# A change to a kernel

A Trainium2 kernel in raw Bass. Each change is traced through the code before it is run; then its result is given, and at the end why.

## The inputs

From the reference program:

~~~python
kernel_name = 'mk_pixart_seq_d2_seqx_r2_33bc91'
~~~

The reference program's inputs, by name, type and shape:

~~~text
x: float32 [8, 512, 512]
ctx_1024: float32 [8, 77, 512]
cond_1024: float32 [8, 512]
L0_xcond_Wq: float32 [512, 512]
L0_xcond_bq: float32 [512]
L0_xcond_Wkv: float32 [512, 1024]
L0_xcond_bkv: float32 [1024]
L0_xcond_Wp: float32 [512, 512]
L0_xcond_bp: float32 [512]
L0_xcond_Wss_q: float32 [512, 1024]
L0_xcond_bss_q: float32 [1024]
L0_xcond_Wss_kv: float32 [512, 1024]
L0_xcond_bss_kv: float32 [1024]
L1_xcond_W_mod: float32 [512, 3072]
L1_xcond_b_mod: float32 [3072]
L1_xcond_W_qkv: float32 [512, 1536]
L1_xcond_b_qkv: float32 [1536]
L1_xcond_W_proj: float32 [512, 512]
L1_xcond_b_proj: float32 [512]
L1_xcond_W_qc: float32 [512, 512]
L1_xcond_b_qc: float32 [512]
L1_xcond_W_kvc: float32 [512, 1024]
L1_xcond_b_kvc: float32 [1024]
L1_xcond_W_cproj: float32 [512, 512]
L1_xcond_b_cproj: float32 [512]
L1_xcond_W_mlp1: float32 [512, 2048]
L1_xcond_b_mlp1: float32 [2048]
L1_xcond_W_mlp2: float32 [2048, 512]
L1_xcond_b_mlp2: float32 [512]
~~~

## The kernel

This version passes the check below. Parts that the changes do not touch are left out, as marked.

~~~python
from contextlib import ExitStack
from dataclasses import dataclass
from concourse import mybir
F32 = mybir.dt.float32
F32R = mybir.dt.float32r
ALU = mybir.AluOpType
ACT = mybir.ActivationFunctionType
AX_X = mybir.AxisListType.X
P = 128
B, N, D = 8, 512, 512
S = 77
NH, HD = 16, 32
GH = P // HD
G = NH // GH
# ... lines 15 to 19 left out
ST = 3 * HD
ST_MAX = ST + 2
# ... lines 22 to 47 left out
        self.sem, self.base, self.by = sem, base, by
# ... lines 49 to 60 left out
    def wait_ge(self, sem, value):
        if self.passed.get(id(sem), 0) < value:
            self.passed[id(sem)] = value
            self.e.wait_ge(sem, value)
class Turns:
    def __init__(self, banks, free):
        self.banks, self.free, self.given, self.of, self.before = list(banks), free, 0, {}, {}
# ... lines 68 to 70 left out
        before, self.free[bk], self.of[key] = self.free.get(bk), freed_at, bk
        self.before[key] = before
        return bk, before
def braid(*generators):
    left = [g for g in generators if g is not None]
    while left:
        for g in list(left):
            if next(g, StopIteration) is StopIteration:
                left.remove(g)
        if left:
            yield
def weave(*generators):
    for _ in braid(*generators):
        pass
def after(steps, generator):
    for _ in range(steps):
        yield
    yield from generator
def some(steps, generator):
    for _ in range(steps):
        next(generator, None)
        yield
# ... lines 93 to 101 left out
def nothing(*_):
    return None
def raw(ap):
    return ap.bitcast(F32)
class Program:
    def __init__(self, nc, a, out, ctx):
# ... lines 108 to 116 left out
        self.ones = self.at("ones", [P, HD], SMALL + 512)
# ... lines 118 to 127 left out
        self.parts = [tuple(self.at(f"x_{p}{i}", [P, KC, N], at + j * 8 * KB, F32R) for j, p in enumerate(("hi", "lo")))
# ... lines 129 to 143 left out
    def at(self, name, shape, offset, dt=F32):
# ... lines 145 to 149 left out
    def ring(self, *banks):
        return Turns(banks, self.banks_free)
# ... lines 152 to 154 left out
        done = Done(self.sems[name], self.totals[name], by)
        self.totals[name] += n * by
        return done
    def slots(self, name, ring, n, dmas=1):
        return SlotsDone([self.count(f"dma_{name}{i}", len(range(i, n, ring)), 16 * dmas) for i in range(ring)])
# ... lines 160 to 162 left out
class Weights:
    AHEAD = 3
# ... lines 165 to 182 left out
    def stage(self, e, sp, p):
        if p >= len(self.pieces):
            return
        w, (c0, c1), (n0, n1), _, _, _ = self.pieces[p]
        if p >= 4:
            sp.wait_ge(*self.hi(p - 4))
            sp.wait_ge(*self.lo(p - 4))
        e.dma_start(self.view(p), w[c0 * P:c1 * P, n0:n1].rearrange("(c p) n -> p c n", p=P)).then_inc(self.staged.sem(p), 16)
# ... lines 191 to 193 left out
        for done in freed_at:
            act.wait_ge(*done)
        e.copy(hi, self.view(p)).then_inc(self.hi.sem, 1)
    def split_lo(self, e, dve, p):
        _, _, _, hi, lo, _ = self.pieces[p]
        dve.wait_ge(*self.staged(p))
        dve.wait_ge(*self.hi(p))
        e.tensor_tensor(lo, self.view(p), raw(hi), ALU.subtract).then_inc(self.lo.sem, 1)
class Norm:
    STEPS, HEAD = 1 + NT + 1 + NT + KC, 1 + NT + 1 + NT
    def __init__(self, k, source, source_ready, eps, mods, mods_ready, buffers, rings, first=1):
        self.k, self.source, self.source_ready, self.eps, self.mods, self.mods_ready = k, source, source_ready, eps, mods, mods_ready
# ... lines 206 to 211 left out
        self.wide = k.count("scalar_norm_float32", B * KC if mods else 0)
        self.hi, self.lo = k.count("scalar_norm_hi", B * KC), k.count("vector_norm_lo", B * KC)
    def parts(self, b):
        return self.k.parts[b % self.buffers]
    def ring(self, b):
        return self.rings[b >= self.first]
# ... lines 218 to 228 left out
    def vector(self, e, dve, b):
        k = self.k
        xn, stats, mean_var, rstd = k.norm_x, k.norm_stats, k.norm_mean_var, k.norm_rstd
        yield
        dve.wait_ge(*self.loaded(b))
        for t in range(NT):
            e.bn_stats(stats[:, t, :], xn[:, t, :]).then_inc(self.stats.sem, 1)
            yield
        dve.wait_ge(*self.stats(b * NT + NT - 1))
        for t in range(NT):
            e.bn_aggr(mean_var[:, t, :], stats[:, t, :]).then_inc(self.aggregated.sem, 1)
        yield
        dve.wait_ge(*self.aggregated(b * NT + NT - 1))
        dve.wait_ge(*self.rstd(2 * b + 1))
        for t in range(NT):
            e.tensor_scalar(xn[:, t, :], xn[:, t, :], mean_var[:, t, 0:1], rstd[:, t:t + 1],
                            ALU.subtract, ALU.mult).then_inc(self.normed.sem, 1)
            yield
        xh, xl = self.parts(b)
        for c in range(KC):
            i = b * KC + c
            dve.wait_ge(*self.hi(i))
            wide = k.wides[k.wide_turns.of[self, i]][:] if self.mods else k.bank[:, self.ring(b).of[self, i], :]
            e.tensor_tensor(xl[:, c, :], wide, raw(xh[:, c, :]), ALU.subtract).then_inc(self.lo.sem, 1)
            yield
    def gpsimd(self, e, pool, b):
        k = self.k
        for _ in range(1 + NT):
            yield
        pool.wait_ge(*self.aggregated(b * NT + NT - 1))
        e.tensor_scalar(k.norm_rstd[:], k.norm_mean_var[:, :, 1], self.eps, None, ALU.add).then_inc(self.rstd.sem, 1)
        pool.wait_ge(*self.rstd(2 * b))
        e.tensor_tensor(k.norm_rstd[:], k.norm_rstd[:], k.minus_half[:], ALU.pow).then_inc(self.rstd.sem, 1)
        for _ in range(1 + NT + KC):
            yield
    def tensor(self, e, pe, b):
# ... lines 265 to 267 left out
        for c in range(KC):
            i = b * KC + c
            pe.wait_ge(*self.normed(b * NT + NT - 1))
            bk, before = self.ring(b).take((self, i), self.wide(i) if self.mods else self.lo(i))
# ... lines 272 to 277 left out
    def scalar(self, e, act, b, *parts_free):
# ... lines 279 to 281 left out
        xh, _ = self.parts(b)
        for done in parts_free:
            act.wait_ge(*done)
        if self.mods and b == 0:
            act.wait_ge(*self.mods_ready)
        for c in range(KC):
            i = b * KC + c
            bank = k.bank[:, self.ring(b).of[self, i], :]
            act.wait_ge(*self.turned(i))
            if self.mods:
                sc, sh = (MODS.index(m) for m in self.mods)
# ... lines 293 to 302 left out
def three_products(pairs):
    return [(l, r) for lh, ll, rh, rl in pairs for l, r in ((lh, rh), (lh, rl), (ll, rh))]
def product(e, out_ap, pairs, chunk_ready=None, at_once=3):
    terms = three_products(pairs)
# ... lines 307 to 320 left out
class PrepareSteps:
    begin: object = nothing
    silu: object = nothing
    bias: object = idle(1)
    modulation: object = idle(3)
    gates: object = nothing
    split: object = nothing
    statistics: object = nothing
    turn: object = idle(1 + TT + KC)
    modulate: object = idle(KC)
    parts: object = idle(KC)
    keys: object = idle(2 * G)
    values: object = idle(TT)
class Prepare:
    def __init__(self, k, w):
# ... lines 336 to 359 left out
        self.results, self.late_results, self.chains = k.ring(0, 1, 2, 3), k.ring(0, 1), k.ring(6, 7)
        self.place()
    def place(self):
        k, at = self.k, self.k.at
        self.xc = at("prepare_context_rows", [P, TT, D], A_AT)
        self.parts = k.pair("prepare_context", [P, KC, CT], A_AT + 10 * KB, A_AT + 10 * KB + 4 * CT * KC)
# ... lines 366 to 410 left out
    def run(self, s, following):
        def splits(l, first, n):
            for i in range(first, first + n):
                s.split(self.piece_at[l] + i)
                yield
        def modulations(*sources):
            for i in sources:
                yield from s.modulation(i)
        s.begin()
        s.statistics()
        s.silu()
# ... lines 422 to 429 stand in the diff
    def late(self, s):
        for i in range(EARLY, len(SOURCES)):
            yield from s.modulation(i)
        s.gates()
    def sync(self, e, sp):
        k = self.k
        def load_modulation(i):
            if i >= 2:
# ... lines 438 to 442 left out
        def begin():
# ... lines 444 to 448 left out
            for p in range(Weights.AHEAD + 1):
                self.w.stage(e, sp, p)
# ... lines 451 to 464 left out
        def split(p):
            if p:
                self.w.stage(e, sp, p + Weights.AHEAD)
        def keys(j):
            yield from self.store_keys(e, sp, j) if j else idle(2 * G)()
        def values(j):
            yield from self.store_values(e, sp, j) if j else idle(TT)()
        return PrepareSteps(begin, modulation=modulation, split=split, keys=keys, values=values)
    def store_keys(self, e, q, j):
        k, l = self.k, 1 - j
        for g in range(G):
            for h in range(2):
# ... lines 477 to 479 left out
                e.dma_start(k.k_ctx[l][:, g * P:(g + 1) * P, h * HALF:(h + 1) * HALF].rearrange("s p t -> p s t"),
                            raw(self.kst[(2 * g + h) % 4][:])).then_inc(self.k_stored[j].sem(2 * g + h), 16)
# ... lines 482 to 489 left out
    def gpsimd(self, e, pool):
        k = self.k
        def begin():
            e.memset(k.ident[:], 0.0).then_inc(self.consts.sem, 1)
            e.memset(k.ones[:], 1.0).then_inc(self.consts.sem, 1)
            e.memset(k.minus_half[:], -0.5).then_inc(self.consts.sem, 1)
            pool.wait_ge(*self.consts(2))
            e.affine_select(out=k.ident[:], in_=k.ident[:], compare_op=ALU.not_equal, fill=1.0, base=0,
                            pattern=[[-1, P]], channel_multiplier=1).then_inc(self.consts.sem, 1)
        def gates():
            pool.wait_ge(*self.gates_copied(0))
            for w in range(4):
                e.dma_start(k.gate_rows[w // 2, w % 2].rearrange("b (c n) -> c b n", n=P),
                            self.gate_turned[w * KC * B:(w + 1) * KC * B, :]).then_inc(self.gates_out.sem, 16)
        def turn(j):
            l = 1 - j
            pool.wait_ge(*self.s_aggr(TT - 1))
            if j:
                pool.wait_ge(*self.s_normed(TT - 1))
            for w, (r, t0, t1) in enumerate(((P, 0, FULL), (CT - FULL * P, FULL, TT))):
                e.tensor_scalar(self.rstd[0:r, t0:t1], self.mean_var[0:r, t0:t1, 1], (1e-5, 1e-6)[l], None,
                                ALU.add).then_inc(self.s_rstd.sem, 1)
                pool.wait_ge(*self.s_rstd(4 * j + 2 * w))
                e.tensor_tensor(self.rstd[0:r, t0:t1], self.rstd[0:r, t0:t1], k.minus_half[0:r, 0:t1 - t0],
                                ALU.pow).then_inc(self.s_rstd.sem, 1)
            for _ in range(1 + TT + KC):
                yield
        def keys(j):
            yield from idle(2 * G)() if j else self.store_keys(e, pool, j)
        def values(j):
            yield from idle(TT)() if j else self.store_values(e, pool, j)
        return PrepareSteps(begin, gates=gates, turn=turn, keys=keys, values=values)
    def vector(self, e, dve):
# ... lines 523 to 585 left out
        def parts(j):
            xh, xl = self.parts
            for c in range(KC):
                dve.wait_ge(*self.t_hi(j * KC + c))
                e.tensor_tensor(xl[:, c, :], self.xT[j][:, c, :], raw(xh[:, c, :]), ALU.subtract).then_inc(self.t_lo.sem, 1)
                yield
        def keys(j):
            bcol = BIAS_AT[("L0_bkv", "L1_b_kvc")[1 - j]]
            for w in range(2 * G):
                i, col = j * 2 * G + w, bcol + w // 2
                tile, before = self.key_slot(j, w)
                dve.wait_ge(*self.k_hi(i))
                dve.wait_ge(*self.bias_copied(0))
                if before:
                    dve.wait_ge(*before)
                e.scalar_tensor_tensor(tile[:, 1, :], k.bank[:, self.results.of["key", i], 0:HALF], k.bias_cols[:, col:col + 1],
                                       raw(tile[:, 0, :]), ALU.add, ALU.subtract).then_inc(self.k_lo.sem, 1)
                yield
# ... lines 604 to 615 left out
        return PrepareSteps(begin, silu, modulation=modulation, split=lambda p: self.w.split_lo(e, dve, p), statistics=statistics,
                            turn=turn, modulate=modulate, parts=parts, keys=keys, values=values)
# ... lines 618 to 621 left out
    def tensor(self, e, pe):
# ... lines 623 to 635 left out
        def modulation(i):
            ring = self.mod_ring(i)
            bk, before = ring.take(("mod", i), self.mod_copied(i))
# ... lines 639 to 648 left out
            bk, before = ring.take(("mod turned", i), self.mod_made(i))
# ... lines 650 to 678 left out
        def keys(j):
            l = 1 - j
            (xh, xl), (wh, wl) = self.parts, self.w_keys[l]
            for g in range(G):
                pe.wait_ge(*self.w.ready(self.piece_at[l] + g))
                for h in range(2):
                    i = j * 2 * G + 2 * g + h
                    bk, before = self.results.take(("key", i), self.k_lo(i))
                    if before:
                        pe.wait_ge(*before)
                    cols, f = slice(h * HALF, (h + 1) * HALF), slice(g * P, (g + 1) * P)
                    whole(product(e, k.bank[:, bk, 0:HALF], [(wh[:, c, f], wl[:, c, f], xh[:, c, cols], xl[:, c, cols])
                                                             for c in range(KC)],
                                  lambda c: pe.wait_ge(*self.t_lo(j * KC + c)))).then_inc(self.kp.sem, 1)
                    yield
        def values(j):
            l = 1 - j
            (xh, xl), (wh, wl) = self.parts, self.w_values[l]
# ... lines 697 to 706 left out
        return PrepareSteps(begin, bias=bias, modulation=modulation, gates=gates, turn=turn, keys=keys, values=values)
    def scalar(self, e, act):
# ... lines 709 to 736 left out
        def parts(j):
            xh, _ = self.parts
            if j:
                act.wait_ge(*self.vp(TT - 1))
            for c in range(KC):
                act.wait_ge(*(self.modulated(2 * c + 1) if j else self.t_wide(2 * c + 1)))
                e.copy(xh[:, c, :], self.xT[j][:, c, :]).then_inc(self.t_hi.sem, 1)
                yield
        def keys(j):
            bcol = BIAS_AT[("L0_bkv", "L1_b_kvc")[1 - j]]
            act.wait_ge(*self.bias_copied(0))
            for w in range(2 * G):
                i, col = j * 2 * G + w, bcol + w // 2
                act.wait_ge(*self.kp(i))
                tile, before = self.key_slot(j, w)
                if before:
                    act.wait_ge(*before)
                e.activation(tile[:, 0, :], k.bank[:, self.results.of["key", i], 0:HALF], ACT.Identity,
                             bias=k.bias_cols[:, col:col + 1], scale=1.0).then_inc(self.k_hi.sem, 1)
                yield
        return PrepareSteps(begin, bias=bias, modulation=modulation, gates=gates, split=lambda p: self.w.split_hi(e, act, p), turn=turn,
                            parts=parts, keys=keys)
# ... lines 759 to 764 stand in the diff
    load_base: object = nothing
    add_base: object = nothing
    fetch: object = idle(1)
    turn: object = idle(Norm.STEPS)
    query: object = idle(4)
    maxima: object = idle(NT)
    max_rows: object = idle(1)
    attend: object = idle(GH)
    finish: object = idle(6)
    project: object = idle(4 * NT)
    values: object = nothing
class CrossAttention:
    LEAD, MAX, ROWS = 4, 3, 2
    HEADS_KEPT = 6
    def __init__(self, k, w, name, layer, ahead, tail, first_banks, first_turns, x_in, x_ready, x_out, eps, mods, mods_ready, wq, bq, wp, bp, at):
        self.k, self.w, self.name, self.layer, self.ahead, self.tail = k, w, name, layer, ahead, tail
# ... lines 781 to 787 stand in the diff
        self.k_loaded, self.v_loaded = k.slots("key_stack", 2, B, 3), k.slots("values", 2, B)
        self.d_loaded = k.slots("key_diagonals", 2, B, 2 * GH)
        self.q_product = c("tensor_queries", n)
        self.q_hi, self.q_lo = c("scalar_queries_hi", n), c("vector_queries_lo", n)
        self.q_stored, self.q_stacked = k.slots("query_store", 2, n), k.slots("query_stack", 4, n, 3)
        self.smax, self.negmax = c("tensor_scores_for_max", n * NT), c("vector_negated_maxima", n * NT)
        self.rows_turned = c("tensor_turned_maxima", n)
        self.row_hi, self.row_lo = c("scalar_max_row_hi", n), c("vector_max_row_lo", n)
        self.rows_put = k.slots("max_rows", 4, n, 2)
        self.score, self.exp = c("tensor_scores_by_key", n * GH), c("scalar_exponentials", n * GH)
        self.av, self.summed = c("tensor_value_sums", n), c("tensor_exponential_sums", n)
        self.heads_copied, self.heads_hi = c("scalar_heads_float32", n), c("scalar_heads_hi", n)
# ... lines 800 to 803 left out
        self.based, self.projected = c("pool_residual_bases", B * NT), c("tensor_projections", B * NT)
        self.added = c("vector_residuals", B * NT)
        self.place()
    def place(self):
        k, at, name = self.k, self.at, self.name
        self.q = [k.at(f"{name}_query_stack{i}", [ST_MAX, GH, N], s_at(o), F32R) for i, o in enumerate(at["q"])]
        self.keys = [k.at(f"{name}_key_stack{i}", [ST_MAX, NH, S], o, F32R) for i, o in enumerate(at["keys"])]
# ... lines 811 to 817 left out
    def set_freed(self, parts, q, keys, diagonals, v, bias, p, o, wide, rows, x, context, negated=()):
        self.freed_parts, self.freed_q, self.freed_p, self.freed_v, self.freed_bias = parts, q, p, v, bias
        self.freed_keys, self.freed_diagonals = keys, diagonals
# ... lines 821 to 834 left out
    def run(self, s, following, beside=None):
        turning = {}
        def quarter(n):
# ... lines 838 to 840 left out
            if g == 0:
                turning[b] = s.turn(b)
                return some(1, turning[b])
            if g == 1:
                return some(NT + 1, turning[b])
            if g == 2:
                return after(1, some(NT, turning[b]))
            return after(1 if n >= self.LEAD else 2, turning[b]) if g == 3 else None
        def splits():
            if self.layer:
                s.load_diagonals(0)
            for m in range(G):
                s.split(self.wq_at + m)
                yield
        def base(b):
            s.load_base(b)
            yield
# ... lines 858 to 863 stand in the diff
        weave(s.fetch(0))
        weave(s.fetch(1))
# ... lines 866 to 871 stand in the diff
        s.load_diagonals(1)
        for n, (b, g) in enumerate(SEQ):
# ... lines 874 to 879 stand in the diff
            side = []
            if g == 1 and b > 0:
                projecting = s.project(b - 1)
            if g > 0 and b > 0:
                tiles = (0, 0, 2, 2)[g]
                part = some(tiles * 4, projecting)
                side += [part] * tiles
            if g == 0 and b > 0:
                side.append(after(1, base(b - 1)))
            if g == 0 and b > 0 and beside:
                side.append(after(1, some(3, beside)))
# ... lines 891 to 894 left out
            if n >= LAST - len(self.ahead):
                side.append(some(self.ahead[n - LAST], following))
            yield from braid(quarter(m) if m < LAST and g == 0 else None, s.attend(n), asking, asking if g >= 2 else None,
# ... lines 898 to 901 left out
            if g == 0 and b + 1 < B:
                s.load_values(b + 1)
            if g == 1 and b > 0:
                s.add_base(b - 1)
            if n == LAST - G:
                s.load_base(B - 1)
            if n == LAST - 2:
                s.add_base(B - 1)
        s.values(LAST - 1)
        yield from s.finish(LAST - 1)
        yield from some(self.tail, following)
        yield from s.project(B - 1)
    def sync(self, e, sp):
        k = self.k
        k_src, v_src = k.k_ctx[self.layer], k.v_ctx[self.layer]
        q_parts = k.q_parts[self.name]
        def load_keys(b):
            if b == 0:
                for done in self.context_stored[0]:
                    sp.wait_ge(*done)
            if b < 2:
                for done in self.freed_keys[b]:
                    sp.wait_ge(*done)
            else:
                sp.wait_ge(*self.score(((b - 2) * G + G - 1) * GH + GH - 1))
            src = k_src[:, :, b * S:(b + 1) * S].rearrange("s (h p) t -> s p h t", p=HD)
            for r, s in ((0, 0), (1, 0), (2, 1)):
                e.dma_start(raw(self.keys[b % 2][r * HD:(r + 1) * HD, :, :]), src[s]).then_inc(self.k_loaded.sem(b), 16)
        def load_diagonals(b):
# ... lines 931 to 933 left out
            if b < 2:
                sp.wait_ge(*self.diagonal_zeros(b))
# ... lines 936 to 938 left out
            for h in range(GH):
                for s in range(2):
                    e.dma_start(raw(self.diagonals[b % 2][h * HD:(h + 1) * HD, :, s, h * S:(h + 1) * S]), src[h, :, :, s]).then_inc(
                        self.d_loaded.sem(b), 16)
        def load_values(b):
# ... lines 944 to 951 left out
        def load_base(b):
# ... lines 953 to 960 left out
            e.dma_start(self.rows(b)[:], self.x_in[b].rearrange("(t p) d -> p t d", p=P)).then_inc(self.x_loaded.sem(b), 16)
        def query(n):
# ... lines 963 to 967 left out
            e.dma_start(q_parts[b, g].rearrange("s f t -> f s t"), raw(k.outs[n % 2][:])).then_inc(self.q_stored.sem(n), 16)
            yield
        def fetch(n):
# ... lines 971 to 977 left out
            for r, s in enumerate((0, 1, 0)):
                e.dma_start(raw(self.q[n % 4][r * HD:(r + 1) * HD, :, :]), q_parts[b, g, s].rearrange(
                    "(h p) t -> p h t", p=HD)).then_inc(self.q_stacked.sem(n), 16)
            yield
        def max_rows(n):
            sp.wait_ge(*self.row_hi(n))
            sp.wait_ge(*self.row_lo(n))
            for w in range(2):
                e.dma_start(raw(self.q[n % 4][ST + w:ST + w + 1].rearrange("a h (t q) -> a (h t) q", q=P)),
                            raw(k.mr[n % 2][:, w, :])).then_inc(self.rows_put.sem(n), 16)
            yield
        def project(b):
            for _ in range(4 * NT - 1):
                yield
# ... lines 992 to 998 stand in the diff
        k = self.k
        def add_base(b):
            pool.wait_ge(*self.x_loaded(b))
            pool.wait_ge(*self.bias_loaded(0))
            rows = self.rows(b)
            for t in range(NT):
                e.tensor_tensor(rows[:, t, :], rows[:, t, :], self.bias_tile[:], ALU.add).then_inc(self.based.sem, 1)
        def load_diagonals(b):
            if b < 2:
                for done in self.freed_diagonals[b]:
                    pool.wait_ge(*done)
                e.memset(raw(self.diagonals[b][:]), 0.0).then_inc(self.diagonal_zeros.sem, 1)
        return ContextSteps(load_diagonals=load_diagonals, add_base=add_base,
# ... lines 1012 to 1022 stand in the diff
            for _ in range(3):
                yield
            out = k.outs[n % 2]
            dve.wait_ge(*self.q_hi(n))
            e.scalar_tensor_tensor(out[:, 1, :], k.bank[:, self.query_ring(n).of["query", n], :], k.bias_cols[:, col:col + 1],
                                   raw(out[:, 0, :]), ALU.add, ALU.subtract).then_inc(self.q_lo.sem, 1)
            yield
        def maxima(n):
# ... lines 1031 to 1043 left out
        def max_rows(n):
            bk = self.max_banks.of["rows", n]
            dve.wait_ge(*self.row_hi(n))
            e.tensor_tensor(k.mr[n % 2][:, 1, :], k.bank[0:GH * NT, bk, 0:P], raw(k.mr[n % 2][:, 0, :]),
                            ALU.subtract).then_inc(self.row_lo.sem, 1)
            yield
        def finish(n):
# ... lines 1051 to 1053 left out
            e.transpose(k.turned[:], k.bank[:, self.pairs.of["sums", n], :]).then_inc(self.sums_turned.sem, 1)
# ... lines 1055 to 1070 left out
            e.tensor_tensor(o[:, 1, :], w[:], raw(o[:, 0, :]), ALU.subtract).then_inc(self.heads_lo.sem, 1)
        def project(b):
            for t in range(NT):
                i = b * NT + t
                for _ in range(3):
                    yield
                bk = self.products.of["project", i]
                dve.wait_ge(*self.projected(i))
                dve.wait_ge(*self.based(i))
# ... lines 1080 to 1086 stand in the diff
        k = self.k
        (qh, ql), (ph, pl) = self.w_q, self.w_p
        def query(n):
            b, g = SEQ[n]
            xh, xl = self.norm.parts(b)
            bk, before = self.query_ring(n).take(("query", n), self.q_lo(n))
            if before:
                pe.wait_ge(*before)
            pe.wait_ge(*self.w.ready(self.wq_at + g))
            f = slice(g * P, (g + 1) * P)
            mm = yield from product(e, k.bank[:, bk, :], [(qh[:, c, f], ql[:, c, f], xh[:, c, :], xl[:, c, :]) for c in range(KC)],
                                    self.norm.chunk(pe, b))
# ... lines 1099 to 1120 left out
        def attend(n):
# ... lines 1122 to 1125 left out
            pe.wait_ge(*self.key_ones(min(b, 1)))
            for h in range(GH):
# ... lines 1128 to 1131 left out
                e.matmul(k.bank[0:S, bk, :], self.keys[b % 2][0:ST_MAX, g * GH + h, :], self.q[n % 4][0:ST_MAX, h, :],
# ... lines 1133 to 1136 left out
        def values(n):
            b, g = SEQ[n]
            bk, before = self.pairs.take(("heads", n), self.heads_copied(n))
# ... lines 1140 to 1147 left out
            bk, before = self.pairs.take(("sums", n), self.sums_turned(n))
            if before:
                pe.wait_ge(*before)
            for h in range(GH):
                mm = e.matmul(k.bank[h * HD:(h + 1) * HD, bk, :], k.ones[0:S, :], self.p[:, (n * GH + h) % self.HEADS_KEPT, :],
                              start=True, stop=True)
            mm.then_inc(self.summed.sem, 1)
        def project(b):
            for t in range(NT):
# ... lines 1157 to 1163 left out
                mm = yield from product(e, k.bank[:, bk, :], [(o[c][:, 0, r], o[c][:, 1, r], ph[:, c, :], pl[:, c, :]) for c in range(KC)])
                mm.then_inc(self.projected.sem, 1)
                yield
        return ContextSteps(turn=lambda b: self.norm.tensor(e, pe, b), query=query, maxima=maxima, max_rows=max_rows,
                            attend=attend, project=project, values=values)
    def scalar(self, e, act):
        k = self.k
        def turn(b):
            return self.norm.scalar(e, act, b, *((self.q_product(b * G - 1),) if b else self.freed_parts))
# ... lines 1173 to 1208 left out
        def finish(n):
# ... lines 1210 to 1217 left out
            e.copy(k.o_wide[n % 2][:], k.bank[:, self.pairs.of["heads", n], :]).then_inc(self.heads_copied.sem, 1)
# ... lines 1219 to 1228 left out
        return ContextSteps(split=lambda p: self.w.split_hi(e, act, p), turn=turn, query=query, max_rows=max_rows,
                            attend=attend, finish=finish)
@dataclass
class QkvSteps:
    begin: object = nothing
    split: object = nothing
    turn: object = idle(Norm.STEPS)
    product: object = nothing
    value: object = nothing
class Qkv:
    STEPS_AT = {0: 1, 2: 2, 3: 2, 4: 1, 5: 2, 6: 2, 7: 1}
    def __init__(self, k, w, x_in, x_ready, mods_ready):
        self.k, self.w = k, w
        self.proj, self.turns = k.ring(5, 0, 1), k.ring(6, 7)
        self.norm = Norm(k, x_in, x_ready, 1e-6, ("a_scale", "a_shift"), mods_ready, 2, (k.ring(2, 3), self.turns))
# ... lines 1244 to 1259 left out
    def set_freed(self, parts, v, bias, third_out):
        self.freed_parts, self.freed_v, self.freed_bias, self.freed_third = parts, v, bias, third_out
    def run(self, s, following):
        s.begin()
        def splits():
            for m in range(G):
                s.split(self.w_at + m)
                yield
        yield from braid(s.turn(0), after(Norm.HEAD, splits()))
        for b in range(B):
            turning = s.turn(b + 1) if b + 1 < B else iter(())
            for m in range(2 * G):
                if b == 0:
                    s.split(self.w_at + G + m)
# ... lines 1274 to 1276 left out
                if b >= B - 3:
                    weave(some(2 if b == B - 1 else 1, following))
                elif b == B - 4 and m == G:
                    next(following)
                yield
            for t in range(NT):
                s.value(b, t)
                next(turning, None)
                if b >= B - 3:
                    weave(some(2 if b == B - 1 else 1, following))
                yield
            weave(turning)
            if B - 6 < b < B - 3:
                next(following)
    def sync(self, e, sp):
# ... lines 1292 to 1296 left out
        def product(b, m):
# ... lines 1298 to 1301 left out
            e.dma_start(dst[b, m % G].rearrange("s f t -> f s t"), raw(k.outs[self.slot(i)][:])).then_inc(self.stored.sem(i), 16)
# ... lines 1303 to 1306 left out
        return QkvSteps(begin, lambda p: self.w.stage(e, sp, p + Weights.AHEAD), lambda b: self.norm.sync(e, sp, b), product, value)
    def gpsimd(self, e, pool):
        return QkvSteps(turn=lambda b: self.norm.gpsimd(e, pool, b))
    def vector(self, e, dve):
        k = self.k
        def product(b, m):
            i, col = b * 2 * G + m, BIAS_AT["L1_b_qkv"] + m
            o = k.outs[self.slot(i)]
            dve.wait_ge(*self.hi(i))
            e.scalar_tensor_tensor(o[:, 1, :], k.bank[:, self.proj.of["qk", i], :], k.bias_cols[:, col:col + 1],
                                   raw(o[:, 0, :]), ALU.add, ALU.subtract).then_inc(self.lo.sem, 1)
        def value(b, t):
            i = b * NT + t
            dve.wait_ge(*self.v_product(i))
            dve.wait_ge(*self.bias_loaded(0))
            if i >= 3:
                dve.wait_ge(*self.v_stored(i - 3))
            else:
                for done in self.freed_v:
                    dve.wait_ge(*done)
            e.tensor_tensor(self.v[i % 3][:], k.bank[:, self.proj.of["value", i], :], self.bias_tile[:],
                            ALU.add).then_inc(self.v_added.sem, 1)
        return QkvSteps(split=lambda p: self.w.split_lo(e, dve, p), turn=lambda b: self.norm.vector(e, dve, b),
                        product=product, value=value)
    def tensor(self, e, pe):
        k = self.k
        def qk(b, m):
            i, f = b * 2 * G + m, slice((m % G) * P, (m % G + 1) * P)
            (wh, wl), (xh, xl) = self.w_qkv[m // G], self.norm.parts(b)
# ... lines 1336 to 1339 left out
            whole(product(e, k.bank[:, bk, :], [(wh[:, c, f], wl[:, c, f], xh[:, c, :], xl[:, c, :]) for c in range(KC)],
                          self.norm.chunk(pe, b))).then_inc(self.product.sem, 1)
        def value(b, t):
            i, r = b * NT + t, slice(t * P, (t + 1) * P)
            (wh, wl), (xh, xl) = self.w_qkv[2], self.norm.parts(b)
# ... lines 1345 to 1350 left out
        return QkvSteps(turn=lambda b: self.norm.tensor(e, pe, b), product=qk, value=value)
    def scalar(self, e, act):
        k = self.k
        def turn(b):
            return self.norm.scalar(e, act, b, *((self.v_product((b - 1) * NT - 1),) if b >= 2 else self.freed_parts[b]))
# ... lines 1356 to 1367 left out
        return QkvSteps(split=lambda p: self.w.split_hi(e, act, p), turn=turn, product=product)
@dataclass
class SelfSteps:
    split: object = nothing
    fetch: object = nothing
    load_values: object = nothing
    load_base: object = nothing
    add_base: object = nothing
# ... lines 1376 to 1380 left out
    values: object = nothing
    sum_pair: object = nothing
class SelfAttention:
    FETCH, MAX, ROWS = 3, 2, 1
    AHEAD = (1, 5, 4, 8, 6)
    def __init__(self, k, w, x_in, x_out, wp):
        self.k, self.w, self.x_in, self.x_out, self.wp = k, w, x_in, x_out, wp
        n, c = LAST, k.count
        self.key_ones = c("vector_self_key_ones", 4)
# ... lines 1390 to 1404 left out
        self.based, self.projected = c("pool_residual_bases", B * NT), c("tensor_projections", B * NT)
        self.gated, self.added = c("vector_gated_rows", B * NT), c("pool_residuals", B * NT)
        self.scores, self.max_banks, self.products, self.last_products = k.ring(0, 1), k.ring(2, 3, 4), k.ring(5), k.ring(0, 1)
        self.heads, self.sums = k.ring(6), k.ring(7)
        self.q = [k.at(f"self_query_stack{i}", [ST_MAX, GH, N], s_at(at), F32R) for i, at in enumerate((0, 16, 80, 48))]
        self.keys = [k.at(f"self_key_stack{i}", [ST_MAX, GH, N], s_at(at + 8), F32R) for i, at in enumerate((0, 16, 80, 48))]
# ... lines 1411 to 1427 left out
    def run(self, s, following):
        for n in range(self.FETCH):
            s.fetch(n)
            if n == self.FETCH - 1:
                s.load_values(0)
            yield
        yield from s.maxima(0)
        yield from braid(s.maxima(1), after(4, s.max_rows(0)))
        yield from braid(s.maxima(2), after(4, s.max_rows(1)))
        for n, (b, g) in enumerate(SEQ):
            if n < G:
                s.split(self.wp_at + n)
            if n + 1 < LAST:
                s.load_values(n + 1)
# ... lines 1442 to 1444 left out
            if g == 1 and b > 0:
                s.add_base(b - 1)
                projecting = s.project(b - 1)
            if g > 0 and b > 0:
                tiles = (0, 1, 2, 1)[g]
                part = after(4 if g == 1 else 0, some(tiles * 4, projecting))
                side += [part] * tiles
            if n >= LAST - len(self.AHEAD):
                side.append(some(self.AHEAD[n - LAST], following))
            yield from braid(s.attend(n), s.finish(n - 1) if n else None, s.maxima(n + self.MAX) if 0 < n < LAST - self.MAX else None,
# ... lines 1455 to 1460 left out
        yield from braid(s.finish(LAST - 1), some(6, following))
        s.add_base(B - 1)
        yield from braid(s.project(B - 1), some(9, following))
    def sync(self, e, sp):
        k = self.k
        def load_values(n):
# ... lines 1467 to 1476 left out
        def load_base(b):
# ... lines 1478 to 1482 left out
            e.dma_start(k.x[:], self.x_in[b].rearrange("(t p) d -> p t d", p=P)).then_inc(self.x_loaded.sem, 16)
            for w in range(2):
                e.dma_start(self.gate[:, w, :], k.gate_rows[0, w, b].partition_broadcast(P)).then_inc(self.gate_loaded.sem, 16)
        def fetch(n):
# ... lines 1487 to 1494 left out
            for r, s in enumerate((0, 1, 0)):
                e.dma_start(raw(self.q[n % 4][r * HD:(r + 1) * HD, :, :]), k.q_parts["self"][b, g, s].rearrange(
                    "(h p) t -> p h t", p=HD)).then_inc(self.q_fetched.sem(n), 16)
            for r, s in enumerate((0, 0, 1)):
                e.dma_start(raw(self.keys[n % 4][r * HD:(r + 1) * HD, :, :]), k.k_self[b, g, s].rearrange(
                    "(h p) t -> p h t", p=HD)).then_inc(self.k_fetched.sem(n), 16)
        def max_rows(n):
            sp.wait_ge(*self.row_hi(n))
            sp.wait_ge(*self.row_lo(n))
            for w in range(2):
                e.dma_start(raw(self.q[n % 4][ST + w:ST + w + 1].rearrange("a h (t q) -> a (h t) q", q=P)),
                            raw(k.mr[n % 2][:, w, :])).then_inc(self.rows_put.sem(n), 16)
# ... lines 1507 to 1513 left out
        return SelfSteps(lambda p: self.w.stage(e, sp, p + Weights.AHEAD), fetch, load_values, load_base,
                         max_rows=max_rows, project=project)
    def gpsimd(self, e, pool):
        k = self.k
        def add_base(b):
# ... lines 1519 to 1548 left out
        return SelfSteps(add_base=add_base, attend=attend, project=project, values=values)
    def vector(self, e, dve):
        k = self.k
        def fetch(n):
# ... lines 1553 to 1556 left out
            e.memset(raw(self.keys[n][ST:ST_MAX]), 1.0).then_inc(self.key_ones.sem, 1)
# ... lines 1558 to 1570 left out
        def max_rows(n):
            dve.wait_ge(*self.row_hi(n))
            e.tensor_tensor(k.mr[n % 2][:, 1, :], k.bank[0:GH * NT, self.max_banks.of["rows", n], 0:P],
                            raw(k.mr[n % 2][:, 0, :]), ALU.subtract).then_inc(self.row_lo.sem, 1)
            yield
        def finish(n):
# ... lines 1577 to 1596 left out
            e.tensor_tensor(o[:, 1, :], w[:], raw(o[:, 0, :]), ALU.subtract).then_inc(self.heads_lo.sem, 1)
# ... lines 1598 to 1612 left out
        return SelfSteps(lambda p: self.w.split_lo(e, dve, p), fetch, maxima=maxima, max_rows=max_rows, finish=finish,
                         project=project)
    def tensor(self, e, pe):
        k = self.k
        ph, pl = self.w_p
        def maxima(n):
            pe.wait_ge(*self.q_fetched(n))
            pe.wait_ge(*self.k_fetched(n))
            for t in range(NT):
                for h in range(GH):
# ... lines 1623 to 1626 left out
                    e.matmul(k.bank[:, bk, :], self.q[n % 4][0:ST, h, t * P:(t + 1) * P], self.keys[n % 4][0:ST, h, :],
# ... lines 1628 to 1636 left out
        def attend(n):
            pe.wait_ge(*self.rows_put(n))
            pe.wait_ge(*self.key_ones(min(n, 3)))
            for kt in range(NT):
                for h in range(GH):
# ... lines 1642 to 1645 left out
                    e.matmul(k.bank[:, bk, :], self.keys[n % 4][0:ST_MAX, h, kt * P:(kt + 1) * P],
                             self.q[n % 4][0:ST_MAX, h, :], start=True, stop=True).then_inc(self.score.sem, 1)
# ... lines 1648 to 1669 left out
        def sum_pair(n, j):
# ... lines 1671 to 1681 left out
            for kt in tiles:
                for h in range(GH):
                    if paired:
                        pe.wait_ge(*self.paired((2 * n + j) * GH + h))
                    mm = e.matmul(k.bank[h * HD:(h + 1) * HD, bk, :], k.ones[:], self.p[kt][:, h, :],
                                  start=kt == 0, stop=kt == tiles[-1] and j == 1)
            mm.then_inc(self.summed.sem, 1)
        def project(b):
            for t in range(NT):
# ... lines 1691 to 1697 left out
                mm = yield from product(e, k.bank[:, bk, :], [(o[c][:, 0, r], o[c][:, 1, r], ph[:, c, :], pl[:, c, :]) for c in range(KC)])
# ... lines 1699 to 1749 left out
class MlpSteps:
    split: object = nothing
    turn: object = idle(Norm.STEPS)
    load: object = nothing
    up: object = nothing
    down: object = nothing
    add_base: object = nothing
    residual: object = nothing
class Mlp:
    LAG = 3
    UP_AHEAD = 3
    def __init__(self, k, w, x_in, x_ready, mods_ready, w_up, w_down):
        self.k, self.w, self.x_in, self.w_up, self.w_down = k, w, x_in, w_up, w_down
        self.banks, self.acc = k.ring(0, 1, 2, 3), k.ring(4, 5, 6, 7)
        self.norm = Norm(k, x_in, x_ready, 1e-6, ("m_scale", "m_shift"), mods_ready, 2, (k.ring(2, 3), self.banks))
# ... lines 1765 to 1773 left out
        self.parts = [k.parts[0], k.pair("mlp_x1", [P, KC, N], A_O, A_O + 8 * KB)]
# ... lines 1775 to 1777 left out
        self.norm.parts = lambda b: self.parts[b % 2]
# ... lines 1779 to 1798 left out
    def set_freed(self, parts, x, gt, wides, third_out):
        self.freed_parts, self.freed_x, self.freed_gt, self.freed_wides, self.freed_third = parts, x, gt, wides, third_out
    def run(self, s):
        def splits():
            for i in range(self.UP_AHEAD):
                s.split(at + i)
                yield
        at = self.up_at[0]
# ... lines 1807 to 1837 left out
    def sync(self, e, sp):
        k = self.k
        def load(b):
# ... lines 1841 to 1845 left out
            e.dma_start(k.x[:], self.x_in[b].rearrange("(t p) d -> p t d", p=P)).then_inc(self.x_loaded.sem, 16)
# ... lines 1847 to 1858 left out
    def gpsimd(self, e, pool):
        k = self.k
        def add_base(b):
            pool.wait_ge(*self.x_loaded(b))
            pool.wait_ge(*self.gate_loaded(b))
            for t in range(NT):
                e.tensor_tensor(k.x[:, t, :], k.x[:, t, :], self.gt[:, 1, :], ALU.add).then_inc(self.based.sem, 1)
        return MlpSteps(turn=lambda b: self.norm.gpsimd(e, pool, b), add_base=add_base)
    def vector(self, e, dve):
        k = self.k
        def up(b, j):
            i = b * JC + j
            h = k.outs[self.hidden_slot(i)]
            dve.wait_ge(*self.hi(i))
            e.tensor_tensor(h[:, 1, :], k.wides[k.wide_turns.of["up", i]][:], raw(h[:, 0, :]), ALU.subtract).then_inc(self.lo.sem, 1)
        def residual(b):
            for t in range(NT):
                i = b * NT + t
                dve.wait_ge(*self.down(self.last_step(b, t)))
                dve.wait_ge(*self.gate_loaded(b))
                dve.wait_ge(*self.based(i))
                rows = k.wides[k.wide_turns.of["gated", i]]
                dve.wait_ge(*k.wide_turns.before["gated", i])
                e.tensor_tensor(rows[:], k.bank[:, self.acc.of["acc", i], :], self.gt[:, 0, :], ALU.mult).then_inc(self.gated.sem, 1)
                dve.wait_ge(*self.gated(i))
                e.tensor_tensor(k.x[:, t, :], rows[:], k.x[:, t, :], ALU.add).then_inc(self.added.sem, 1)
        return MlpSteps(lambda p: self.w.split_lo(e, dve, p), lambda b: self.norm.vector(e, dve, b), up=up, residual=residual)
    def tensor(self, e, pe):
        k = self.k
        def up(b, j):
# ... lines 1889 to 1894 left out
            whole(product(e, k.bank[:, bk, :], [(uh[:, c, :], ul[:, c, :], xh[:, c, :], xl[:, c, :]) for c in range(KC)],
                          self.norm.chunk(pe, b))).then_inc(self.up.sem, 1)
# ... lines 1897 to 1912 left out
        return MlpSteps(turn=lambda b: self.norm.tensor(e, pe, b), up=up, down=down)
# ... lines 1914 to 1948 left out
class Whole:
    PIECES = 4 * G + 2 * (G + KC) + 3 * G + KC + 2 * JC
    def __init__(self, k):
# ... lines 1952 to 1992 left out
        l0.set_freed(parts=(prepare.mod_product(EARLY - 1),),
                     q=((prepare.vp(TT - 1),),) * 2 + ((prepare.vp(2 * TT - 1),),) * 2,
                     keys=((prepare.t_lo(KC - 1),),) * 2, diagonals=((), keys_stored),
# ... lines 1996 to 1998 left out
        qkv.set_freed(parts=((l0.q_product(last),), (l0_score(last), l0.x_stored(B - 1))), v=(l0.projected(tiles - NT),), bias=(late_mods,),
                      third_out=(l0.based(tiles), prepare.mod_turned(len(SOURCES) - 1), prepare.gates_out(3)))
# ... lines 2001 to 2011 left out
        cross.set_freed(parts=(qkv.v_product(tiles - NT),), q=((self_score(last - 1),),) * 2 + ((self_score(last),),) * 2,
                        keys=((self_score(last - 2),), (attention.projected(tiles),)),
# ... lines 2014 to 2018 left out
        mlp.set_freed(parts=((cross.q_product(last),), (cross.projected(tiles),)), x=(cross.x_stored(B - 1),),
                      gt=(attention.av(LAST * NT - 1),), wides=(attention.added(tiles),) * 2,
                      third_out=(cross.based(tiles),))
# ... lines 2022 to 2027 left out
        for stage in (self.prepare.run(s.prepare, l0), l0, qkv, attention, cross, mlp):
# ... lines 2029 to 2037 left out
    def vector(self, e):
        dve = Port(e)
        self.run(AllSteps(self.prepare.vector(e, dve), self.l0.vector(e, dve), self.qkv.vector(e, dve),
                          self.attention.vector(e, dve), self.cross.vector(e, dve), self.mlp.vector(e, dve)))
    def gpsimd(self, e):
        pool = Port(e)
        self.run(AllSteps(self.prepare.gpsimd(e, pool), self.l0.gpsimd(e, pool), self.qkv.gpsimd(e, pool),
                          self.attention.gpsimd(e, pool), self.cross.gpsimd(e, pool), self.mlp.gpsimd(e, pool)))
    def sync(self, e):
        sp = Port(e)
        self.run(AllSteps(self.prepare.sync(e, sp), self.l0.sync(e, sp), self.qkv.sync(e, sp),
                          self.attention.sync(e, sp), self.cross.sync(e, sp), self.mlp.sync(e, sp)))
        for done in self.k.all_dmas():
# ... lines 2051 to 2080 left out
~~~

## The check

Each version is built for the chip and then run in the instruction-level simulator with its race detector on. The run must end, and the outputs must be finite and agree with the reference within bounds. A version can fail by a data race, a semaphore race, a deadlock, NaN or inf, wrong values, a read of memory that it has not written, or a refusal by the build. The simulator fills memory that was never written with NaN and refuses most reads of bytes that still belong to an earlier tile. The race detector takes semaphore waits and drains, with what follows from them, as order. Queue order serves between TensorE's matmuls and transposes, except in the row-tile case below; on another engine it does not order a compute instruction's write after an earlier compute instruction's read, whatever the distance. It also counts as data races, when nothing orders them, two engines on one PSUM bank and 32-partition quadrant, reads included; two matmuls from different row tiles of one tiling mode into one bank and quadrant; and two Pool instructions in which different Q7 cores both read or both write the same 16 partitions, the cores being counted from each operand's start partition. A wait on an engine's compute instruction covers its earlier compute instructions. Most reads of SBUF or PSUM bytes last written under another tensor's name are refused, padding included.

## Change 1, to the kernel above

~~~diff
--- before.py
+++ after.py
@@ -422,8 +422,8 @@
         yield from braid(s.turn(0), after(1 + TT, s.parts(0)), after(1 + TT, splits(1, 0, G)), after(1 + TT, s.bias()))
         yield from braid(s.keys(0), splits(1, G, G), s.turn(1), after(1, modulations(0, 1)), some(10, following))
         yield from braid(s.values(0), modulations(2), modulations(3), after(1, s.modulate()), after(3, some(4, following)))
-        yield from braid(s.parts(1), some(9, following), splits(0, 0, 2 * G))
-        yield from s.keys(1)
+        yield from braid(s.parts(1), some(9, following), splits(0, 0, G))
+        yield from braid(s.keys(1), splits(0, G, G))
         values = s.values(1)
         yield from braid(some(1, following), some(3, values))
         yield from braid(some(11, following), after(2, slowly(4, values)))
@@ -759,6 +759,7 @@
 @dataclass
 class ContextSteps:
     split: object = nothing
+    ones: object = nothing
     load_keys: object = nothing
     load_diagonals: object = nothing
     load_values: object = nothing
@@ -781,7 +782,7 @@
         self.x_in, self.x_out, self.wq, self.bq, self.wp, self.bp, self.at = x_in, x_out, wq, bq, wp, bp, at
         self.products, self.first_products = k.ring(4, 5), k.ring(*first_banks)
         self.scores, self.max_banks, self.pairs = k.ring(0, 1), k.ring(2, 3), k.ring(6, 7)
-        self.norm = Norm(k, x_in, x_ready, eps, mods, mods_ready, 1, (k.ring(*first_turns), self.pairs), 2)
+        self.norm = Norm(k, x_in, x_ready, eps, mods, mods_ready, 1, (k.ring(*first_turns), self.pairs), 1 + layer)
         n, c = LAST, k.count
         self.bias_loaded = c("dma_projection_bias", 1, 16)
         self.key_ones, self.diagonal_zeros = c("vector_key_ones", 2), c("pool_diagonal_zeros", 2)
@@ -858,6 +859,8 @@
         yield from braid(s.turn(0), after(Norm.HEAD, splits()))
         for n in range(2):
             yield from braid(s.query(n), quarter(n))
+            if not self.layer:
+                s.ones(n)
         if not self.layer:
             s.load_diagonals(0)
         yield
@@ -866,6 +869,8 @@
         yield from braid(s.query(2), s.maxima(0), quarter(2))
         yield from braid(s.query(3), s.maxima(1), s.max_rows(0), quarter(3))
         weave(s.fetch(2))
+        if self.layer:
+            s.ones(0)
         s.load_keys(0)
         s.load_values(0)
         yield from braid(s.maxima(2), s.max_rows(1))
@@ -874,6 +879,8 @@
             if n < G:
                 s.split(self.wp_at + n)
             if g == 0 and b + 1 < B:
+                if self.layer and b == 0:
+                    s.ones(1)
                 s.load_keys(b + 1)
             if g == 2 and b + 2 < B:
                 s.load_diagonals(b + 2)
@@ -992,7 +999,7 @@
             sp.wait_ge(*self.added(b * NT + NT - 1))
             e.dma_start(self.x_out[b].rearrange("(t p) d -> p t d", p=P), self.rows(b)[:]).then_inc(self.x_stored.sem(b), 16)
             yield
-        return ContextSteps(lambda p: self.w.stage(e, sp, p + Weights.AHEAD), load_keys, load_diagonals, load_values,
+        return ContextSteps(lambda p: self.w.stage(e, sp, p + Weights.AHEAD), nothing, load_keys, load_diagonals, load_values,
                             load_base, fetch=fetch, turn=lambda b: self.norm.sync(e, sp, b), query=query, max_rows=max_rows,
                             project=project)
     def gpsimd(self, e, pool):
@@ -1012,11 +1019,10 @@
                             turn=lambda b: self.norm.gpsimd(e, pool, b))
     def vector(self, e, dve):
         k = self.k
-        def load_keys(b):
-            if b < 2:
-                for done in self.freed_keys[b]:
-                    dve.wait_ge(*done)
-                e.memset(raw(self.keys[b][ST:ST_MAX]), 1.0).then_inc(self.key_ones.sem, 1)
+        def ones(b):
+            for done in self.freed_keys[b]:
+                dve.wait_ge(*done)
+            e.memset(raw(self.keys[b][ST:ST_MAX]), 1.0).then_inc(self.key_ones.sem, 1)
         def query(n):
             b, g = SEQ[n]
             col = BIAS_AT[self.bq] + g
@@ -1080,7 +1086,7 @@
                 rows = self.rows(b)
                 e.tensor_tensor(rows[:, t, :], k.bank[:, bk, :], rows[:, t, :], ALU.add).then_inc(self.added.sem, 1)
                 yield
-        return ContextSteps(split=lambda p: self.w.split_lo(e, dve, p), load_keys=load_keys,
+        return ContextSteps(split=lambda p: self.w.split_lo(e, dve, p), ones=ones,
                             turn=lambda b: self.norm.vector(e, dve, b),
                             query=query, maxima=maxima, max_rows=max_rows, finish=finish, project=project)
     def tensor(self, e, pe):
~~~

### Trace

1. The hunks in order.
 - `Prepare.run`: the eight layer-0 weight splits, formerly all braided with `parts(1)`, become four with `parts(1)` and four with `keys(1)`. Touches weight pieces, staging views, `staged`/`hi`/`lo`.
 - `ContextSteps`: new field `ones`, second position.
 - `Norm(...)`: last argument goes from 2 to `1 + layer`. Layer 0's batch 1 turns move from `first_turns` to `pairs`, banks 6 and 7.
 - `CrossAttention.run`: layer 0 calls `ones(0)` and `ones(1)` after queries 0 and 1. Layer 1 calls `ones(0)` before `load_keys(0)` and `ones(1)` before `load_keys(1)`.
 - `sync`: positional `nothing` for the new field.
 - `vector`: `load_keys` is renamed `ones` and loses its `b < 2` test.
 - `vector` return: `ones=ones`.

2. Is any constructor misaligned by the new field? `sync` passes split, `nothing`, `load_keys`, `load_diagonals`, `load_values`, `load_base`, which matches the order split, ones, load_keys, load_diagonals, load_values, load_base. The gpsimd, vector, tensor and scalar constructors use keywords. `nothing(*_)` accepts an argument. Aligned.

3. Splits. `keys(1)` has l = 0, and its PE part waits on `self.w.ready(self.piece_at[l] + g)` for g = 0..3. Those are the first four pieces, split in the preceding braid. Let the base be p0. The second four, p0+4..p0+7, go in rounds 1 to 4 of the eight rounds of `keys(1)`. They are complete before `values = s.values(1)` first steps.
 Is the piece order kept? The following stage's first braid has `Norm.STEPS` = 1+4+1+4+4 = 14 steps, its splits in steps 11 to 14. The 10 + 4 steps already spent place them before this braid. The next nine steps, 15 to 23, hold no split. The global order stays as before.

4. Can SP close a cycle, since `keys(1)` on SP is `store_keys`? Round 1: store key 0 of this half, then stage p0+7, which needs `hi`/`lo` of p0+3, from the earlier braid. Round 2: store the next key, then stage p0+8, needing p0+4, which ACT and DVE split in round 1. Piece p0+4 was staged at the split of p0+1. In round 4, ACT splits p0+7, staged by SP in round 1 after a store of key 0. That store depends on DVE's `k_lo`, emitted in round 1. Every edge leads back to an equal or earlier round, with the key work first in it. The `freed_at` events of these pieces are in lines left out; a later split cannot outrun an event that an earlier one waited for, and the same waits remain attached to it. No cycle appears.

5. When does layer 0's `ones` run? Query 0 with quarter(0) takes four steps, 15 to 18; `ones(0)` comes in step 19. Query 1 with quarter(1), which is `some(NT + 1, ...)`, takes five, 19 to 23. `ones(1)` runs in step 24, the `some(1, following)` beside `values(1)`. So the first memset falls in round 5 of the `parts(1)` braid, and prepare is still live. Question: does rows 96..97 of a key stack cover bytes still in use?
 The memset waits on `freed_keys[b]`, set as `keys=((prepare.t_lo(KC - 1),),) * 2`. That event is the last DVE read in `parts(0)`, `self.xT[0][:, 3, :]`. Each DVE step there waits `t_hi`, so ACT's reads of `xT[0]` are covered as well. The `at` offsets are left out, but the sizes agree: one key stack is 16 * 77 * 4 = 4928 bytes per partition, two are 9856, and `xT[0]` is 4 * 616 * 4 = 9856. The event is the right one for that buffer. `parts(1)` uses `xT[1]`. Nothing printed writes `xT[0]` after its parts.

6. Did the old placement supply waits that the new one lacks? In the old order DVE had also passed later prepare waits. These would matter only if the key stacks overlaid something used after `t_lo(3)`, such as `xc` or the key staging tiles. The printed event and the byte match speak against that, though the offsets are unseen. This remains a small residual.

7. Memset against the DMA load: the load writes `r * HD:(r + 1) * HD` for r = 0..2, rows 0..95; the memset writes ST..ST_MAX, rows 96..97. They are disjoint. The start partition 96 begins a quadrant, as before. `attend` still waits `key_ones(min(b, 1))`; there are two increments on DVE in order, b = 0 then 1, for each layer. For layer 1 the calls sit immediately before the old positions, with `b == 0` guarding the second. The counts total 2, and SP's `load_keys` keeps its own waits on `freed_keys`.

8. Norm ring. For layer 0, `self.rings[b >= self.first]` selects `pairs` at b = 1. The PE and ACT both call `self.ring(b)`, and DVE does so where the norm has no `mods`, so the lookup agrees. When do these transposes run? Step 24 is the bare yield. Steps 25 to 29 hold query 2, maxima(0) and quarter(2), `after(1, some(NT, ...))`. Steps 30 to 35 hold query 3 and quarter(3), `after(2, turning)`, with transposes in 32 to 35. All lie inside `some(11, following)`, beside `values(1)`.

9. Could bank 6 or 7 be held open by a product that PE has not finished, giving a deadlock? The prepare chains use banks 6 and 7, but modulations 0 to 3 belong to the earlier braids, and the late ones run from `beside` in the main loop. Prepare values have `TT` steps, and `results` is banks 0..3; their products are in lines left out, while the sibling keys are wrapped by `whole`. Maxima use 2 and 3. Query 2 and 3 choose a ring in a line left out; `products` is 4 and 5. No printed open accumulation holds 6 or 7 in steps 32 to 35.

10. Reuse: `take` returns the bank's previous freeing event through the shared `banks_free`, so the first batch-1 chunk inherits the last chain event on its bank. Chunk c+2 inherits the release of chunk c, `lo` or `wide`. Then `values(0)` takes the same banks for heads and sums, inheriting chunks 2 and 3; the sums branch shows `pe.wait_ge(*before)`. DVE's `lo` waits `hi`, so it covers ACT's read of the bank. The PSUM rule that two engines on one bank and quadrant collide is met by those waits, as the Trainium skill's "PSUM — Partial Sum Buffer" page requires a guard by bank.

11. Weighing. The splits retain order and readiness; the field alignment holds; the ring change is covered by the shared bank ledger. The riskiest new access is the early memset of `self.keys[b][ST:ST_MAX]` during prepare, closed by `dve.wait_ge(*done)` on `prepare.t_lo(KC - 1)`, with the 9856-byte match supporting it. The unseen offsets and first banks leave a modest risk of a race or deadlock. The forecast is a pass.

Verdict before the run: it passes the check (chance of passing: 83 in 100).

### Result

The version passed the check.

## Why change 1 passed

A near version failed with a data race:

~~~text
RaceCondition: Serialization hazard (Pool instruction with Q7 core 6 writing SBUF partitions 96-111 then Pool instruction with Q7 core 0 writing SBUF partitions 96-111): the earlier instruction is Pool instruction #420 and engine Pool is only synchronized with Pool instructions through #416 when the current instruction issues; two Q7 cores both reading, or both writing, the same 16 SBUF partitions at the same time can corrupt data and hang the Pool engine (seen on trn2 hardware). Make the Pool engine wait for the earlier instruction's completion before it issues the current one.
Earlier instruction:
[cut]
~~~

From that version to this one (the hunks that bear on the fault; 5 others are left out):

~~~diff
--- before.py
+++ after.py
@@ -785,5 +786,5 @@
         n, c = LAST, k.count
         self.bias_loaded = c("dma_projection_bias", 1, 16)
-        self.key_ones, self.diagonal_zeros = c("pool_key_ones", 2), c("pool_diagonal_zeros", 2)
+        self.key_ones, self.diagonal_zeros = c("vector_key_ones", 2), c("pool_diagonal_zeros", 2)
         self.k_loaded, self.v_loaded = k.slots("key_stack", 2, B, 3), k.slots("values", 2, B)
         self.d_loaded = k.slots("key_diagonals", 2, B, 2 * GH)
@@ -1009,15 +1016,12 @@
                     pool.wait_ge(*done)
                 e.memset(raw(self.diagonals[b][:]), 0.0).then_inc(self.diagonal_zeros.sem, 1)
-        def load_keys(b):
-            if b < 2:
-                for done in self.freed_keys[b]:
-                    pool.wait_ge(*done)
-                pool.wait_ge(*self.diagonal_zeros(b))
-                e.memset(raw(self.keys[b][ST:ST_MAX]), 1.0).then_inc(self.key_ones.sem, 1)
-                pool.wait_ge(*self.key_ones(b))
-        return ContextSteps(load_keys=load_keys, load_diagonals=load_diagonals, add_base=add_base,
+        return ContextSteps(load_diagonals=load_diagonals, add_base=add_base,
                             turn=lambda b: self.norm.gpsimd(e, pool, b))
     def vector(self, e, dve):
         k = self.k
+        def ones(b):
+            for done in self.freed_keys[b]:
+                dve.wait_ge(*done)
+            e.memset(raw(self.keys[b][ST:ST_MAX]), 1.0).then_inc(self.key_ones.sem, 1)
         def query(n):
             b, g = SEQ[n]
@@ -1083,5 +1087,5 @@
                 e.tensor_tensor(rows[:, t, :], k.bank[:, bk, :], rows[:, t, :], ALU.add).then_inc(self.added.sem, 1)
                 yield
-        return ContextSteps(split=lambda p: self.w.split_lo(e, dve, p),
+        return ContextSteps(split=lambda p: self.w.split_lo(e, dve, p), ones=ones,
                             turn=lambda b: self.norm.vector(e, dve, b),
                             query=query, maxima=maxima, max_rows=max_rows, finish=finish, project=project)
~~~

The riskiest access is the early write of key rows 96 and 97. It now runs on the Vector engine as `e.memset(raw(self.keys[b][ST:ST_MAX]), 1.0)`, after `for done in self.freed_keys[b]: dve.wait_ge(*done)`. In layer 0 that event is `prepare.t_lo(KC - 1)`. The loads write rows 0 to 95, and `attend` waits for `key_ones`.

The near version issued the same memset from Pool. Its operand starts at partition 96, so core 0 serves 96-111. A Pool operand starting at partition 0 gives those partitions to core 6. The near version waited for `diagonal_zeros(b)` before the memset, which covers only Pool work up to that zeroing. In layer 1, `load_diagonals(0)` comes before self attention's last base and residual adds on Pool, so later Pool writes can remain uncovered. The message says Pool was synchronized through #416 while #420 was the earlier writer. #420 is likely a full-height write; the message is cut and does not name it.

The deciding rule is the checker's, stated by the message: two Q7 cores may not both write the same 16 partitions unordered. Moving the memset to Vector removes the core 0 writer. The kernel before change 1 already had it on Vector, which protected it there.

The trace in hindsight. Step 5 decided it, with step 7: the wait on `t_lo(3)`, the sizes 4928 and 9856 bytes, and rows 96-97 apart from 0-95 all recount. So do the 14 norm steps, `ones` at following steps 19 and 24, and transposes in 32 to 35. Steps 4, 6, 8, 9 and 10 leaned partly on left-out lines: freeing events, buffer offsets, the quarter mapping, value products and query ring. The pass settles those doubts for the simulator only; a chip run is not run. The trace never considered the Q7 rule, which its version avoids by keeping the memset on Vector.

To carry over. When a small write starting at a high partition is placed on Pool, count its Q7 cores from that start and check for a Pool wait covering every earlier full-height write. When such a write is moved earlier on Vector, check that its freeing event still covers the last use of those bytes.
